# A change to a kernel

A Trainium2 kernel in raw Bass. Each change is traced through the code before it is run; then its result is given, and at the end why.

## The inputs

From the reference program:

~~~python
kernel_name = 'mk_adaln_ffn_d1_seqx_r8_0ed05b'
~~~

The reference program's inputs, by name, type and shape:

~~~text
x: float32 [2, 512, 128]
cond_512: float32 [2, 64]
L0_cond_down_project: float32 [128, 32]
L0_cond_down_gamma: float32 [64, 32]
L0_cond_down_beta: float32 [64, 32]
L0_cond_up_project: float32 [32, 128]
L0_cond_up_gamma: float32 [64, 128]
L0_cond_up_beta: float32 [64, 128]
L0_ffn_gate_W: float32 [8, 128]
L0_ffn_w1_e: float32 [8, 128, 512]
L0_ffn_w3_e: float32 [8, 128, 512]
L0_ffn_w2_e: float32 [8, 512, 128]
L0_ffn_w1_s: float32 [8, 128, 64]
L0_ffn_w3_s: float32 [8, 128, 64]
L0_ffn_w2_s: float32 [8, 64, 128]
~~~

## The kernel

This version passes the check below. Parts that the changes do not touch are left out, as marked.

~~~python
from contextlib import ExitStack
import concourse.bass as bass
from concourse import mybir
F32 = mybir.dt.float32
F32R = mybir.dt.float32r
BF16 = mybir.dt.bfloat16
I32 = mybir.dt.int32
U32 = mybir.dt.uint32
ALU = mybir.AluOpType
ACT = mybir.ActivationFunctionType
AX = mybir.AxisListType.X
P = 128
TOPK = 2
RING = 4
AHEAD = 3
RAW = 3
def build(nc, x_cols, params, w13, w2, out, B):
    D, T = x_cols.shape
    S = T // B
    TT = T // P
    TB = S // P
    E = w13.shape[1] - 1
    F = w13.shape[2] // 2
    FC = F // P
    H = 32
    C = 64
    SHARED = E
    UNITS = B * FC
    NT = TOPK * TT + E - 1
    NTP = NT + NT % 2
    PAIRS = TOPK * TT
    ALPHA = 0.5
    GATE_SHARED = ALPHA / E
    MODS = 2 * H + 2 * D
    AT_MODS, AT_COND, AT_DOWN, AT_UP = 0, MODS, MODS + B, MODS + B + H
    AT_GATE = AT_UP + D
    assert D == P and S == F == 512 and UNITS == 8 and NT == 23 and AT_GATE + E == params.shape[1]
    with ExitStack() as ctx:
        def sb(name, shape, dt=F32):
            return ctx.enter_context(nc.sbuf_tensor(name, shape, dt))
        def psum(name, shape, dt=F32):
            return ctx.enter_context(nc.psum_tensor(name, shape, dt))
        def sem(name):
            return ctx.enter_context(nc.semaphore(name))
        x2_rows = nc.dram_tensor("x2_rows", [T, 2 * D], F32R, kind="Internal").ap()
        sum_b = nc.dram_tensor("sum_b", [T + P, D], F32, kind="Internal").ap()
        sums = [out, sum_b]
        raw = sb("raw", [P, RAW, 3 * F])
        w13_hi = sb("w13_hi", [P, E + 1, 2 * F], F32R)
        w13_lo = sb("w13_lo", [P, E + 1, 2 * F], F32R)
        w2_parts = sb("w2_parts", [P, E + 1, FC, 2, D], F32R)
        pr = sb("pr", [P, params.shape[1]])
        xT = sb("xT", [P, T])
        cond_wide = sb("cond_wide", [C, B, P])
        w_down = sb("w_down", [P, B, H])
        w_up = sb("w_up", [H, B, D])
        small = sb("small", [P, T])
        inner = small[0:H]
        yT = small[:, 0:S]
        x2T = sb("x2T", [P, T])
        x2h = sb("x2h", [P, T], F32R)
        x2l = sb("x2l", [P, T], F32R)
        x2_parts = sb("x2_parts", [P, TT, 2, D], F32R)
        ident = sb("ident", [P, P])
        ident_r = sb("ident_r", [P, P], F32R)
        zeros = sb("zeros", [P, D])
        warm = sb("warm", [P, 512], BF16)
        desc = sb("desc", [P, E])
        thresholds = sb("thresholds", [P, TT])
        tile_iota = sb("tile_iota", [P, NTP])
        slot_iota = sb("slot_iota", [P, P])
        token_iota = sb("token_iota", [P, TT])
        dump_row = sb("dump_row", [P, 1])
        before = sb("before", [P, P], BF16)
# ... lines 75 to 80 left out
        chosen = sb("chosen", [P, TOPK, TT, E])
        sel = sb("sel", [P, TT, E], BF16)
        exps = sb("exps", [P, TT, E])
        exp_second = sb("exp_second", [P, TT])
        total = sb("total", [P, TT])
        gates = sb("gates", [P, TOPK, TT])
        filled = sb("filled", [P, E, TT])
        base = sb("base", [P, 4, 4 + E])
        place = sb("place", [P, TT, E])
        place_of = sb("place_of", [P, TOPK, TT, E])
        pos_f = sb("pos_f", [P, PAIRS])
        pos = sb("pos", [P, PAIRS], I32)
        in_tile = sb("in_tile", [P, PAIRS], I32)
        tile_at = sb("tile_at", [P, PAIRS], I32)
        hot_slot = sb("hot_slot", [P, PAIRS, P], F32R)
        hot_tile = sb("hot_tile", [P, PAIRS, NTP])
        payload = sb("payload", [P, PAIRS, 3], F32R)
        spread = sb("spread", [P, PAIRS, 3, NTP], F32R)
# ... lines 99 to 113 left out
        y = small[:, S + 2 * D:S + 4 * D].rearrange("p (s d) -> p s d", s=2)
        shared_rows = x2T[:].rearrange("p (j d) -> p j d", d=D)
        gu = psum("gu", [P, 4, 512])
        hT = psum("hT", [P, 2, 512])
        px = psum("px", [P, 512])
        py = psum("py", [P, 512])
        params_in, x_in = sem("params_in"), sem("x_in")
        raw_in = [sem(f"raw_in{r}") for r in range(RAW)]
        consts, consts_step, warm_ready = sem("consts"), sem("consts_step"), sem("warm_ready")
        hi_done = sem("hi_done")
        lo_vector, lo_pool = sem("lo_vector"), sem("lo_pool")
        cond_ready, mods_done, scaled = sem("cond_ready"), sem("mods_done"), sem("scaled")
        down_ready, up_ready = sem("down_ready"), sem("up_ready")
        inner_done, relu_done, adapted = sem("inner_done"), sem("relu_done"), sem("adapted")
        x2_done, x2h_done, x2l_done = sem("x2_done"), sem("x2h_done"), sem("x2l_done")
        rows_turned, rows_done, x2_stored = sem("rows_turned"), sem("rows_done"), sem("x2_stored")
        step_done = sem("step_done")
        logits_done, below_done, second_done, exps_done = (
            sem("logits_done"), sem("below_done"), sem("second_done"), sem("exps_done"))
        sel_done, places_done, hot_done, dispatched = (
            sem("sel_done"), sem("places_done"), sem("hot_done"), sem("dispatched"))
        src_ready, dst_ready, experts_ready = sem("src_ready"), sem("dst_ready"), sem("experts_ready")
        g_done, u_done, silu_done, h_done = sem("g_done"), sem("u_done"), sem("silu_done"), sem("h_done")
        hh_done, hl_done = sem("hh_done"), sem("hl_done")
        unit_added = sem("unit_added")
        yT_copied, y_turned, shared_done = sem("yT_copied"), sem("y_turned"), sem("shared_done")
        gathered = [sem(f"gathered{r}") for r in range(RING)]
        scattered = [sem(f"scattered{s}") for s in range(2)]
# ... lines 142 to 145 left out
        def expert_at(n):
            return SHARED if n == 0 else n - 1
        def lo_count(n):
            if n in LO_ON_POOL:
                return lo_pool, 2 * (LO_ON_POOL.index(n) + 1)
            return lo_vector, 2 * sum(m not in LO_ON_POOL for m in range(n + 1))
        def w2_raw(r):
            return raw[:, r, 2 * F:3 * F].rearrange("p (c d) -> p c d", c=FC)
        def tile_loop(eng, first, last, step):
            rounds = (last - first + 1) // RING
            with eng.Fori(0, rounds) as i:
                for k in range(RING):
                    step(RING * i + (first + k), i + (first + k) // RING, (first + k) % RING)
            for t in range(first + RING * rounds, last + 1):
                step(t, t // RING, t % RING)
        @block.sync
        def _(sp):
            sp.dma_start(pr[:], params).then_inc(params_in, 16)
            sp.dma_start(xT[:], x_cols).then_inc(x_in, 16)
            for n in range(E + 1):
                e, r = expert_at(n), n % RAW
                if n >= RAW:
                    split_by, count = lo_count(n - RAW)
                    sp.wait_ge(split_by, count)
                sp.dma_start(raw[:, r, 0:2 * F], w13[:, e]).then_inc(raw_in[r], 16)
                sp.dma_start(raw[:, r, 2 * F:3 * F], w2[:, e]).then_inc(raw_in[r], 16)
                if n == 2:
                    sp.wait_ge(consts, 1)
                    sp.dma_start(out[T:T + P], zeros[:]).then_inc(zeros_set, 16)
                    sp.dma_start(sum_b.rearrange("(a p) d -> p a d", p=P),
                                 zeros[:].unsqueeze(1).to_broadcast([P, TT + 1, D])).then_inc(zeros_set, 16)
                if n in (STORE_AFTER, STORE_AFTER + 1):
                    b = n - STORE_AFTER
                    sp.wait_ge(rows_done, b + 1)
                    sp.dma_start(x2_rows.rearrange("(j p) d -> p j d", p=P)[:, TB * b:TB * b + TB].bitcast(F32),
                                 x2_parts[:, TB * b:TB * b + TB].rearrange("p j k d -> p j (k d)").bitcast(F32)
                                 ).then_inc(x2_stored, 16)
            for b in range(B):
                sp.wait_ge(shared_done, b + 1)
                sp.dma_start(out[S * b:S * b + S].rearrange("(j p) d -> p j d", p=P),
                             shared_rows[:, TB * b:TB * b + TB]).then_inc(sums_set, 16)
            sp.wait_ge(sums_set, 16 * B)
            sp.wait_ge(zeros_set, 16 * 2)
            sp.wait_ge(x2_stored, 16 * B)
        @block.gpsimd
        def _(pool):
            nc.gpsimd.memset(warm[:], 0.0).then_inc(warm_ready, 1)
            nc.gpsimd.memset(ident[:], 0.0).then_inc(consts_step, 1)
            nc.gpsimd.memset(before[:], 0.0).then_inc(consts_step, 1)
            nc.gpsimd.memset(ones[:], 1.0).then_inc(consts_step, 1)
            pool.wait_ge(consts_step, 3)
            nc.gpsimd.affine_select(out=ident[:], in_=ident[:], compare_op=ALU.not_equal, fill=1.0,
                                    base=0, pattern=[[-1, P]], channel_multiplier=1).then_inc(consts_step, 1)
            nc.gpsimd.affine_select(out=before[:], in_=before[:], compare_op=ALU.is_ge, fill=1.0,
                                    base=0, pattern=[[-1, P]], channel_multiplier=1).then_inc(consts_step, 1)
            pool.wait_ge(consts_step, 5)
            nc.gpsimd.tensor_copy(ident_r[:], ident[:]).then_inc(consts_step, 1)
            for ap, pattern, start, per_partition in (
                (desc[:], [[-1, E]], E, 0),
                (thresholds[:], [[P, TT]], 0, 0),
                (tile_iota[:], [[1, NTP]], 0, 0),
                (slot_iota[:], [[1, P]], 0, 0),
                (token_iota[:], [[P, TT]], 1, 1),
                (dump_row[:], [[0, 1]], T + 1, 1),
            ):
                nc.gpsimd.iota(ap, pattern=pattern, base=start, channel_multiplier=per_partition,
                               allow_small_or_imprecise_dtypes=True).then_inc(consts_step, 1)
            nc.gpsimd.memset(zeros[:], 0.0).then_inc(consts_step, 1)
            pool.wait_ge(consts_step, 13)
            nc.gpsimd.memset(thresholds[:, 0:1], -1.0).then_inc(consts, 1)
            def weights_lo(n, part):
                e, r = expert_at(n), n % RAW
                pool.wait_ge(hi_done, n + 1)
                if part == 0:
                    nc.gpsimd.tensor_tensor(w13_lo[:, e], raw[:, r, 0:2 * F], w13_hi[:, e].bitcast(F32),
                                            ALU.subtract).then_inc(lo_pool, 1)
                else:
                    nc.gpsimd.tensor_tensor(w2_parts[:, e, :, 1], w2_raw(r), w2_parts[:, e, :, 0].bitcast(F32),
                                            ALU.subtract).then_inc(lo_pool, 1)
            def unit_lo(u):
                pool.wait_ge(hh_done, u + 1)
                nc.gpsimd.tensor_tensor(hl[:, u % 2], h[:, u % 2], hh[:, u % 2].bitcast(F32),
                                        ALU.subtract).then_inc(hl_done, 1)
            for n in LO_ON_POOL:
                weights_lo(n, 0)
# ... lines 231 to 233 left out
            def gather(t):
                if t >= RING:
                    pool.wait_ge(xT_done, t - RING + 1)
                nc.gpsimd.indirect_dma_start(
                    out=xg[:, t % RING], out_offset=None, in_=x2_rows,
                    in_offset=bass.IndirectOffsetOnAxis(ap=src_idx[:, t:t + 1], axis=0),
                ).then_inc(gathered[t % RING], 16)
            def scatter_add(t):
                pool.wait_ge(y_out, t + 1)
                if t >= 2:
                    pool.wait_ge(scattered[t % 2], 16 * (t // 2))
                nc.gpsimd.indirect_dma_start(
                    out=sums[t % 2], out_offset=bass.IndirectOffsetOnAxis(ap=dst_idx[:, t:t + 1], axis=0),
                    in_=y[:, t % 2], in_offset=None, compute_op=ALU.add,
                ).then_inc(scattered[t % 2], 16)
            pool.wait_ge(x2_stored, 16 * B)
            pool.wait_ge(src_ready, 1)
            for t in range(RING):
                gather(t)
                if FIRST_GATHERS + t < UNITS:
                    unit_lo(FIRST_GATHERS + t)
            for u in range(FIRST_GATHERS + RING, UNITS):
                unit_lo(u)
            pool.wait_ge(dst_ready, 1)
            pool.wait_ge(zeros_set, 16 * 2)
            pool.wait_ge(sums_set, 16 * B)
            for t in range(RING, RING + AHEAD):
                gather(t)
            for t in range(NT):
                if t + RING + AHEAD < NT:
                    gather(t + RING + AHEAD)
                scatter_add(t)
            pool.wait_ge(scattered[0], 16 * ((NT + 1) // 2))
            pool.wait_ge(scattered[1], 16 * (NT // 2))
            pool.dma_start(out[0:T], sum_b[0:T], accum_op=ALU.add,
                           max_dma_last_dim=8192).then_inc(merged, 16)
            pool.wait_ge(merged, 16)
        @block.scalar
        def _(act):
            def weights_hi(n):
                e, r = expert_at(n), n % RAW
                act.wait_ge(raw_in[r], 32 * (n // RAW + 1))
                nc.scalar.activation(w13_hi[:, e], raw[:, r, 0:2 * F], ACT.Copy)
                nc.scalar.activation(w2_parts[:, e, :, 0], w2_raw(r), ACT.Copy).then_inc(hi_done, 1)
            def silu_g(n, s):
                act.wait_ge(g_done, n + 1)
                nc.scalar.activation(silu[:, s], gu[:, s], ACT.Silu).then_inc(silu_done, 1)
            def rows_out(b):
                act.wait_ge(rows_turned, b + 1)
                nc.scalar.activation(x2_parts[:, TB * b:TB * b + TB].rearrange("p j k d -> p (j k d)"),
                                     hT[:].rearrange("p k c -> p (k c)"), ACT.Copy).then_inc(rows_done, 1)
            def unit_hi(u):
                act.wait_ge(h_done, u + 1)
                if u >= 2:
                    act.wait_ge(unit_added, u - 1)
                nc.scalar.activation(hh[:, u % 2], h[:, u % 2], ACT.Copy).then_inc(hh_done, 1)
            def shared_out(b):
                act.wait_ge(y_turned, b + 1)
                nc.scalar.activation(shared_rows[:, TB * b:TB * b + TB].rearrange("p j d -> p (j d)"), py[:],
                                     ACT.Copy).then_inc(shared_done, 1)
            weights_hi(0)
            weights_hi(1)
            for b in range(B):
                act.wait_ge(inner_done, b + 1)
                nc.scalar.activation(inner[:, S * b:S * b + S], gu[0:H, 2 + b], ACT.Relu).then_inc(relu_done, 1)
            for b in range(B):
                act.wait_ge(x2_done, b + 1)
                nc.scalar.activation(x2h[:, S * b:S * b + S], x2T[:, S * b:S * b + S], ACT.Copy).then_inc(x2h_done, 1)
            weights_hi(2)
            rows_out(0)
            act.wait_ge(second_done, 1)
            nc.scalar.activation(exps[:], below[:, 0], ACT.Exp).then_inc(exps_done, 1)
            nc.scalar.activation(exp_second[:], top[:, 1], ACT.Exp).then_inc(exps_done, 1)
            silu_g(0, 0)
            rows_out(1)
            for u in range(1, UNITS):
                silu_g(u, u % 2)
                unit_hi(u - 1)
                if u in (1, 3, 4):
                    weights_hi((3, 0, 4, 5)[u - 1])
                if u == FC + 2:
                    shared_out(0)
            def split_x(t, s):
                act.wait_ge(xT_done, t + 1)
                nc.scalar.activation(xs[:, s].rearrange("p k q -> p (k q)"), px[:, 0:2 * P],
                                     ACT.Copy).then_inc(xs_done, 1)
            def split_h(t, s):
                act.wait_ge(hT_done, t + 1)
                nc.scalar.activation(hh[:, s], hT[:, s], ACT.Copy).then_inc(hh_done, 1)
            def y_first(t, s):
                act.wait_ge(y_done, t + 1)
                nc.scalar.activation(y_main[:, s], py[:, 0:D], ACT.Copy).then_inc(y_main_done, 1)
            unit_hi(UNITS - 1)
            split_x(0, 0)
            def step(t, turn, r):
                s = r % 2
                silu_g(UNITS + t, s)
                split_x(t + 1, 1 - s)
                if not isinstance(t, int) or t >= 1:
                    split_h(t - 1, 1 - s)
                if not isinstance(t, int) or t >= 2:
                    y_first(t - 2, s)
# ... lines 336 to 346 left out
            y_first(NT - 2, (NT - 2) % 2)
            y_first(NT - 1, (NT - 1) % 2)
        @block.vector
        def _(dve):
            tt, ts, stt = nc.vector.tensor_tensor, nc.vector.tensor_scalar, nc.vector.scalar_tensor_tensor
            reduce = nc.vector.tensor_reduce
            steps = [0]
            def step_on(ins, wait=True):
                steps[0] += 1
                ins.then_inc(step_done, 1)
                if wait:
                    dve.wait_ge(step_done, steps[0])
            def wide(a):
                return a.unsqueeze(2).to_broadcast([P, TT, E])
            def weights_lo(n):
                e, r = expert_at(n), n % RAW
                dve.wait_ge(hi_done, n + 1)
                tt(w13_lo[:, e], raw[:, r, 0:2 * F], w13_hi[:, e].bitcast(F32), ALU.subtract).then_inc(lo_vector, 1)
                tt(w2_parts[:, e, :, 1], w2_raw(r), w2_parts[:, e, :, 0].bitcast(F32),
                   ALU.subtract).then_inc(lo_vector, 1)
            def unit_mix(u):
                dve.wait_ge(u_done, u + 1)
                dve.wait_ge(silu_done, u + 1)
                if u >= 2:
                    dve.wait_ge(hl_done, u - 1)
                stt(h[:, u % 2], silu[:, u % 2], GATE_SHARED, gu[:, 2 + u % 2], ALU.mult, ALU.mult).then_inc(h_done, 1)
            def yT_out(b):
                dve.wait_ge(unit_added, FC * (b + 1))
                if b:
                    dve.wait_ge(y_turned, b)
                tt(yT, hT[:, 0], xT[:, S * b:S * b + S], ALU.add).then_inc(yT_copied, 1)
            dve.wait_ge(params_in, 16)
            nc.vector.tensor_copy(cond_wide[:], pr[0:C, AT_COND:AT_COND + B].unsqueeze(2).to_broadcast([C, B, P])
                                  ).then_inc(cond_ready, 1)
            dve.wait_ge(mods_done, 1)
            tt(w_down[:], gu[:, 0:2, 0:H], pr[:, AT_DOWN:AT_DOWN + H].unsqueeze(1).to_broadcast([P, B, H]),
               ALU.mult).then_inc(scaled, 1)
            tt(w_up[:], gu[0:H, 0:2, 2 * H:2 * H + D], pr[0:H, AT_UP:AT_UP + D].unsqueeze(1).to_broadcast([H, B, D]),
               ALU.mult).then_inc(scaled, 1)
            dve.wait_ge(scaled, 1)
            tt(w_down[:], w_down[:], gu[:, 0:2, H:2 * H], ALU.add).then_inc(down_ready, 1)
            dve.wait_ge(scaled, 2)
            tt(w_up[:], w_up[:], gu[0:H, 0:2, 2 * H + D:2 * H + 2 * D], ALU.add).then_inc(up_ready, 1)
            step_on(nc.vector.memset(base[:], 0.0), wait=False)
            weights_lo(1)
            dve.wait_ge(x_in, 16)
            for b in range(B):
                dve.wait_ge(adapted, b + 1)
                tt(x2T[:, S * b:S * b + S], hT[:, b], xT[:, S * b:S * b + S], ALU.add).then_inc(x2_done, 1)
            for b in range(B):
                dve.wait_ge(x2h_done, b + 1)
                tt(x2l[:, S * b:S * b + S], x2T[:, S * b:S * b + S], x2h[:, S * b:S * b + S].bitcast(F32),
                   ALU.subtract).then_inc(x2l_done, 1)
            dve.wait_ge(consts, 1)
            desc_w = desc[:].unsqueeze(1).to_broadcast([P, TT, E])
            def pick(k, logits, signal):
                step_on(reduce(top[:, k], logits, AX, ALU.max))
                tt(below[:, k], logits, wide(top[:, k]), ALU.subtract).then_inc(signal, 1)
                dve.wait_ge(signal, 1)
                step_on(stt(cand[:], below[:, k], 0.0, desc_w, ALU.is_equal, ALU.mult))
                step_on(reduce(best[:], cand[:], AX, ALU.max))
                step_on(tt(chosen[:, k], cand[:], wide(best[:]), ALU.is_equal))
            dve.wait_ge(logits_done, 1)
            pick(0, px[:, 0:TT * E].rearrange("p (j e) -> p j e", e=E), below_done)
            step_on(stt(left[:], chosen[:, 0], -1e30, below[:, 0], ALU.mult, ALU.add))
            pick(1, left[:], second_done)
            tt(sel[:], chosen[:, 0], chosen[:, 1], ALU.add).then_inc(sel_done, 1)
            unit_mix(0)
            dve.wait_ge(exps_done, 1)
            step_on(reduce(total[:], exps[:], AX, ALU.add))
            step_on(nc.vector.reciprocal(gates[:, 0], total[:]))
            dve.wait_ge(exps_done, 2)
            step_on(tt(gates[:, 1], gates[:, 0], exp_second[:], ALU.mult))
            step_on(ts(gates[:], gates[:], 1.0 - ALPHA, None, ALU.mult))
            dve.wait_ge(places_done, 1)
            step_on(tt(filled[:], px[:, TT * E:TT * E + E].unsqueeze(2).to_broadcast([P, E, TT]),
                       thresholds[:].unsqueeze(1).to_broadcast([P, E, TT]), ALU.is_gt))
            step_on(reduce(base[:, 0, 4:], filled[:], AX, ALU.add))
            for k, by in enumerate((1, 2, 4)):
                step_on(tt(base[:, k + 1, 4:], base[:, k, 4:], base[:, k, 4 - by:4 - by + E], ALU.add))
            unit_mix(1)
            step_on(stt(place[:], base[:, 3, 3:3 + E].unsqueeze(1).to_broadcast([P, TT, E]), float(P),
                        px[:, 0:TT * E].rearrange("p (j e) -> p j e", e=E), ALU.mult, ALU.add))
            step_on(tt(place_of[:], chosen[:], place[:].unsqueeze(1).to_broadcast([P, TOPK, TT, E]), ALU.mult))
            step_on(reduce(pos_f[:], place_of[:].rearrange("p k j e -> p (k j) e"), AX, ALU.add))
            step_on(nc.vector.tensor_copy(pos[:], pos_f[:]))
            step_on(ts(in_tile[:], pos[:], P - 1, None, ALU.bitwise_and), wait=False)
            step_on(ts(tile_at[:], pos[:], P.bit_length() - 1, None, ALU.logical_shift_right))
            step_on(tt(hot_tile[:], tile_at[:].unsqueeze(2).to_broadcast([P, PAIRS, NTP]),
                       tile_iota[:].unsqueeze(1).to_broadcast([P, PAIRS, NTP]), ALU.is_equal), wait=False)
            for k in range(TOPK):
                step_on(nc.vector.tensor_copy(payload[:, TT * k:TT * k + TT, 0], token_iota[:]), wait=False)
            flat_gates = gates[:].rearrange("p k j -> p (k j)")
            step_on(nc.vector.tensor_copy(payload[:, :, 1], flat_gates))
            step_on(tt(payload[:, :, 2], flat_gates, payload[:, :, 1].bitcast(F32), ALU.subtract))
            unit_mix(2)
            step_on(tt(spread[:], hot_tile[:].unsqueeze(2).to_broadcast([P, PAIRS, 3, NTP]),
                       payload[:].bitcast(F32).unsqueeze(3).to_broadcast([P, PAIRS, 3, NTP]), ALU.mult), wait=False)
            for k in range(TOPK):
                tt(hot_slot[:, TT * k:TT * k + TT], in_tile[:, TT * k:TT * k + TT].unsqueeze(2).to_broadcast([P, TT, P]),
                   slot_iota[:].unsqueeze(1).to_broadcast([P, TT, P]), ALU.is_equal).then_inc(hot_done, 1)
                if k == 0:
                    unit_mix(3)
            step_on(tt(passed[:], tile_iota[:].unsqueeze(2).to_broadcast([P, NTP, E]),
                       base[:, 3, 4:].unsqueeze(1).to_broadcast([P, NTP, E]), ALU.is_ge))
            step_on(reduce(expert_of[:], passed[:], AX, ALU.add))
            ts(tile_expert[:], expert_of[:], float(E - 1), None, ALU.min).then_inc(experts_ready, 1)
            unit_mix(4)
            dve.wait_ge(dispatched, 1)
            step_on(nc.vector.tensor_copy(slot_info[:], px[:, 0:3 * NTP].rearrange("p (c t) -> p c t", c=3)))
            ts(src_idx[:], slot_info[:, 0], -1.0, 0.0, ALU.add, ALU.max).then_inc(src_ready, 1)
            step_on(tt(slot_gate[:], slot_info[:, 1], slot_info[:, 2], ALU.add), wait=False)
            step_on(ts(empty[:], slot_info[:, 0], 0.0, dump_row[:, 0:1], ALU.is_equal, ALU.mult))
            stt(dst_idx[:], slot_info[:, 0], -1.0, empty[:], ALU.add, ALU.add).then_inc(dst_ready, 1)
            unit_mix(5)
            yT_out(0)
            weights_lo(3)
            unit_mix(6)
            weights_lo(4)
            unit_mix(7)
            weights_lo(5)
            def mix(t, s):
                dve.wait_ge(u_done, UNITS + t + 1)
                dve.wait_ge(silu_done, UNITS + t + 1)
                stt(h[:, s], silu[:, s], slot_gate[:, bass.ds(t, 1)], gu[:, 2 + s], ALU.mult,
                    ALU.mult).then_inc(h_done, 1)
            def split_h(t, s):
                dve.wait_ge(hh_done, UNITS + t + 1)
                tt(hl[:, s], hT[:, s], hh[:, s].bitcast(F32), ALU.subtract).then_inc(hl_done, 1)
            def y_rows(t, s, sent):
                dve.wait_ge(y_main_done, t + 1)
                if sent is not None:
                    dve.wait_ge(scattered[s], 16 * sent)
                tt(y[:, s], y_main[:, s], py[:, D:2 * D], ALU.add).then_inc(y_out, 1)
            yT_out(1)
            def step(t, turn, r):
                s = r % 2
                mix(t, s)
                if not isinstance(t, int) or t >= 1:
                    split_h(t - 1, 1 - s)
                if not isinstance(t, int) or t >= 4:
                    y_rows(t - 2, s, RING // 2 * turn + r // 2 - 1)
                elif t >= 2:
                    y_rows(t - 2, s, None)
# ... lines 491 to 499 left out
        def _(pe):
            mm = nc.tensor.matmul
            pe.wait_ge(warm_ready, 1)
            for _ in range(WARM):
                mm(py[:], warm[:, 0:P], warm[:], start=True, stop=True)
            pe.wait_ge(cond_ready, 1)
            for b in range(B):
                i = mm(gu[:, b, 0:MODS], cond_wide[:, b], pr[0:C, AT_MODS:AT_MODS + MODS], start=True, stop=True)
            i.then_inc(mods_done, 1)
            pe.wait_ge(x_in, 16)
            pe.wait_ge(down_ready, 1)
            for b in range(B):
                mm(gu[0:H, 2 + b], w_down[:, b], xT[:, S * b:S * b + S], start=True, stop=True).then_inc(inner_done, 1)
            pe.wait_ge(up_ready, 1)
            for b in range(B):
                pe.wait_ge(relu_done, b + 1)
                mm(hT[:, b], w_up[:, b], inner[:, S * b:S * b + S], start=True, stop=True).then_inc(adapted, 1)
            for j in range(TT):
                pe.wait_ge(x2_done, j // TB + 1)
                i = mm(px[:, E * j:E * j + E], x2T[:, P * j:P * j + P], pr[:, AT_GATE:AT_GATE + E],
                       start=True, stop=True)
            i.then_inc(logits_done, 1)
            def unit1(u):
                b, c, s = u // FC, u % FC, u % 2
                pe.wait_ge(x2l_done, b + 1)
                if u >= 2:
                    pe.wait_ge(h_done, u - 1)
                tokens = slice(S * b, S * b + S)
                for part, done in ((0, g_done), (1, u_done)):
                    cols = slice(F * part + P * c, F * part + P * c + P)
                    acc = gu[:, 2 * part + s]
                    mm(acc, w13_hi[:, SHARED, cols], x2h[:, tokens], start=True, stop=False)
                    mm(acc, w13_hi[:, SHARED, cols], x2l[:, tokens], start=False, stop=False)
                    mm(acc, w13_lo[:, SHARED, cols], x2h[:, tokens], start=False, stop=True).then_inc(done, 1)
            def unit2(u):
                b, c, s = u // FC, u % FC, u % 2
                pe.wait_ge(hl_done, u + 1)
                if u == FC:
                    pe.wait_ge(yT_copied, 1)
                hi, lo = w2_parts[:, SHARED, c, 0], w2_parts[:, SHARED, c, 1]
                mm(hT[:, 0], hi, hh[:, s], start=(c == 0), stop=False)
                mm(hT[:, 0], lo, hh[:, s], start=False, stop=False)
                mm(hT[:, 0], hi, hl[:, s], start=False, stop=(c == FC - 1)).then_inc(unit_added, 1)
            def turn_y(b):
                pe.wait_ge(yT_copied, b + 1)
                if b:
                    pe.wait_ge(shared_done, b)
                for j in range(TB):
                    i = nc.tensor.transpose(py[:, P * j:P * j + P], yT[:, P * j:P * j + P], ident[:])
                i.then_inc(y_turned, 1)
            def turn_rows(b):
                pe.wait_ge(x2l_done, b + 1)
                if b:
                    pe.wait_ge(rows_done, b)
                for j in range(TB):
                    for k, part in enumerate((x2h, x2l)):
                        i = nc.tensor.transpose(
                            hT[:, j // 2, 256 * (j % 2) + P * k:256 * (j % 2) + P * k + P].bitcast(F32R),
                            part[:, S * b + P * j:S * b + P * j + P], ident_r[:])
                i.then_inc(rows_turned, 1)
# ... lines 560 to 569 left out
            for j in range(TT):
                i = mm(px[:, TT * E:TT * E + E], ones[:], sel[:, j], start=(j == 0), stop=(j == TT - 1))
            i.then_inc(places_done, 1)
            turn_rows(1)
            unit1(1)
# ... lines 575 to 594 left out
            def transpose_x(t, turn, r):
                pe.wait_ge(gathered[r], 16 * (turn + 1))
                for k in range(2):
                    i = nc.tensor.transpose(px[:, P * k:P * k + P].bitcast(F32R), xg[:, r, P * k:P * k + P], ident_r[:])
                i.then_inc(xT_done, 1)
            expert = [pe.alloc_register(f"expert{r}") for r in range(RING)]
            def load_expert(t, r):
                pe.reg_load(expert[r], tile_expert[0:1, bass.ds(t, 1)])
            def layer1(t, r, load=True):
                e, s = pe.snap(expert[r], min_val=0, max_val=E), r % 2
                pe.wait_ge(xs_done, t + 1)
                for part, done in ((0, g_done), (1, u_done)):
                    if part and load:
                        load_expert(t + 1, (r + 1) % RING)
                    acc = gu[:, 2 * part + s]
                    cols = slice(part * F, part * F + F)
                    mm(acc, xs[:, s, 0], w13_hi[:, bass.ds(e, 1), cols], start=True, stop=False)
                    mm(acc, xs[:, s, 0], w13_lo[:, bass.ds(e, 1), cols], start=False, stop=False)
                    mm(acc, xs[:, s, 1], w13_hi[:, bass.ds(e, 1), cols], start=False, stop=True).then_inc(done, 1)
            def transpose_h(t, s):
                pe.wait_ge(h_done, UNITS + t + 1)
                for c in range(FC):
                    i = nc.tensor.transpose(hT[:, s, P * c:P * c + P], h[:, s, P * c:P * c + P], ident[:])
                i.then_inc(hT_done, 1)
            def layer2(t, r, first=False):
                e, s = pe.snap(expert[r], min_val=0, max_val=E), r % 2
                pe.wait_ge(hl_done, UNITS + t + 1)
                if first:
                    pe.wait_ge(shared_done, B)
                else:
                    pe.wait_ge(y_out, t)
                for c in range(FC):
                    f = slice(P * c, P * c + P)
                    mm(py[:, 0:2 * D], hh[:, s, f],
                       w2_parts[:, bass.ds(e, 1), c].rearrange("p e k d -> p (e k d)"), start=(c == 0), stop=False)
                    i = mm(py[:, 0:D], hl[:, s, f],
                           w2_parts[:, bass.ds(e, 1), c, 0].rearrange("p e d -> p (e d)"),
                           start=False, stop=(c == FC - 1))
                i.then_inc(y_done, 1)
            def step(t, turn, r):
                layer1(t, r)
                if not isinstance(t, int) or t >= 1:
                    transpose_x(t + 1, turn + (r + 1) // RING, (r + 1) % RING)
                    transpose_h(t - 1, (r + 1) % 2)
                if not isinstance(t, int) or t >= 2:
                    layer2(t - 2, (r + 2) % RING, first=isinstance(t, int) and t == 2)
# ... lines 641 to 655 left out
            tile_loop(pe, LOOP_FROM, NT - 2, step)
            layer1(NT - 1, (NT - 1) % RING, load=False)
            transpose_h(NT - 2, (NT - 2) % 2)
            layer2(NT - 3, (NT - 3) % RING)
            transpose_h(NT - 1, (NT - 1) % 2)
            layer2(NT - 2, (NT - 2) % RING)
            layer2(NT - 1, (NT - 1) % RING)
WARM = 12
STORE_AFTER = 4
FIRST_GATHERS = 5
LOOP_FROM = 6
LO_ON_POOL = (0, 2)
def kernel(**inputs):
    import numpy as np
    import concourse.bacc as bacc
    from concourse.bass_utils import run_bass_kernel_spmd
    given = {k: np.asarray(v) for k, v in inputs.items()}
    x = given["x"]
    B, S, D = x.shape
    E, _, F = given["L0_ffn_w1_e"].shape
    w1_s, w3_s, w2_s = (given["L0_ffn_" + n] for n in ("w1_s", "w3_s", "w2_s"))
    w1 = np.concatenate([given["L0_ffn_w1_e"].transpose(1, 0, 2), w1_s.transpose(1, 0, 2).reshape(D, 1, F)], axis=1)
    w3 = np.concatenate([given["L0_ffn_w3_e"].transpose(1, 0, 2), w3_s.transpose(1, 0, 2).reshape(D, 1, F)], axis=1)
    w2 = np.concatenate([given["L0_ffn_w2_e"], w2_s.reshape(1, F, D)], axis=0)
    small = [np.concatenate([given["L0_cond_" + n] for n in ("down_gamma", "down_beta", "up_gamma", "up_beta")], axis=1),
             given["cond_512"].T, given["L0_cond_down_project"], given["L0_cond_up_project"], given["L0_ffn_gate_W"].T]
    params = np.concatenate([np.pad(a, ((0, 128 - a.shape[0]), (0, 0))) for a in small], axis=1)
    laid = {
        "x_cols": x.reshape(B * S, D).T,
        "params": params,
        "w13": np.concatenate([w1, w3], axis=2),
        "w2": w2.reshape(E + 1, F // 128, 128, D).transpose(2, 0, 1, 3).reshape(128, E + 1, F // 128 * D),
    }
    nc = bacc.Bacc("TRN2", target_bir_lowering=False, num_devices=1)
    arrays, args = {}, []
    for name, a in laid.items():
        a = np.ascontiguousarray(a)
        arrays["in_" + name] = a
        args.append(nc.dram_tensor("in_" + name, a.shape, mybir.dt.from_np(a.dtype), kind="ExternalInput").ap())
    args.append(nc.dram_tensor("out_0", (B * S + 128, D), F32, kind="ExternalOutput").ap())
    build(nc, *args, B)
    result = run_bass_kernel_spmd(nc, [arrays], core_ids=[0]).results[0]["out_0"]
    return result[:B * S].reshape(B, S, D)
~~~

## The check

Each version is built for the chip and then run in the instruction-level simulator with its race detector on. The run must end, and the outputs must be finite and agree with the reference within bounds. A version can fail by a data race, a semaphore race, a deadlock, NaN or inf, wrong values, a read of memory that it has not written, or a refusal by the build. The simulator fills memory that was never written with NaN and refuses most reads of bytes that still belong to an earlier tile.

## Change 1, to the kernel above

~~~diff
--- before.py
+++ after.py
@@ -61,6 +61,7 @@
         x2h = sb("x2h", [P, T], F32R)
         x2l = sb("x2l", [P, T], F32R)
         x2_parts = sb("x2_parts", [P, TT, 2, D], F32R)
+        gate_parts = sb("gate_parts", [P, 2, E], F32R)
         ident = sb("ident", [P, P])
         ident_r = sb("ident_r", [P, P], F32R)
         zeros = sb("zeros", [P, D])
@@ -118,7 +119,8 @@
         px = psum("px", [P, 512])
         py = psum("py", [P, 512])
         params_in, x_in = sem("params_in"), sem("x_in")
-        raw_in = [sem(f"raw_in{r}") for r in range(RAW)]
+        w13_in = [sem(f"w13_in{r}") for r in range(RAW)]
+        w2_in = [sem(f"w2_in{r}") for r in range(RAW)]
         consts, consts_step, warm_ready = sem("consts"), sem("consts_step"), sem("warm_ready")
         hi_done = sem("hi_done")
         lo_vector, lo_pool = sem("lo_vector"), sem("lo_pool")
@@ -127,7 +129,7 @@
         inner_done, relu_done, adapted = sem("inner_done"), sem("relu_done"), sem("adapted")
         x2_done, x2h_done, x2l_done = sem("x2_done"), sem("x2h_done"), sem("x2l_done")
         rows_turned, rows_done, x2_stored = sem("rows_turned"), sem("rows_done"), sem("x2_stored")
-        step_done = sem("step_done")
+        step_done, gate_done, slot_done = sem("step_done"), sem("gate_done"), sem("slot_done")
         logits_done, below_done, second_done, exps_done = (
             sem("logits_done"), sem("below_done"), sem("second_done"), sem("exps_done"))
         sel_done, places_done, hot_done, dispatched = (
@@ -167,8 +169,8 @@
                 if n >= RAW:
                     split_by, count = lo_count(n - RAW)
                     sp.wait_ge(split_by, count)
-                sp.dma_start(raw[:, r, 0:2 * F], w13[:, e]).then_inc(raw_in[r], 16)
-                sp.dma_start(raw[:, r, 2 * F:3 * F], w2[:, e]).then_inc(raw_in[r], 16)
+                sp.dma_start(raw[:, r, 0:2 * F], w13[:, e]).then_inc(w13_in[r], 16)
+                sp.dma_start(raw[:, r, 2 * F:3 * F], w2[:, e]).then_inc(w2_in[r], 16)
                 if n == 2:
                     sp.wait_ge(consts, 1)
                     sp.dma_start(out[T:T + P], zeros[:]).then_inc(zeros_set, 16)
@@ -212,10 +214,13 @@
                                allow_small_or_imprecise_dtypes=True).then_inc(consts_step, 1)
             nc.gpsimd.memset(zeros[:], 0.0).then_inc(consts_step, 1)
             pool.wait_ge(consts_step, 13)
+            for k in range(TOPK):
+                nc.gpsimd.tensor_copy(payload[:, TT * k:TT * k + TT, 0], token_iota[:]).then_inc(consts_step, 1)
+            pool.wait_ge(consts_step, 15)
             nc.gpsimd.memset(thresholds[:, 0:1], -1.0).then_inc(consts, 1)
             def weights_lo(n, part):
                 e, r = expert_at(n), n % RAW
-                pool.wait_ge(hi_done, n + 1)
+                pool.wait_ge(hi_done, 2 * n + part + 1)
                 if part == 0:
                     nc.gpsimd.tensor_tensor(w13_lo[:, e], raw[:, r, 0:2 * F], w13_hi[:, e].bitcast(F32),
                                             ALU.subtract).then_inc(lo_pool, 1)
@@ -272,8 +277,9 @@
         def _(act):
             def weights_hi(n):
                 e, r = expert_at(n), n % RAW
-                act.wait_ge(raw_in[r], 32 * (n // RAW + 1))
-                nc.scalar.activation(w13_hi[:, e], raw[:, r, 0:2 * F], ACT.Copy)
+                act.wait_ge(w13_in[r], 16 * (n // RAW + 1))
+                nc.scalar.activation(w13_hi[:, e], raw[:, r, 0:2 * F], ACT.Copy).then_inc(hi_done, 1)
+                act.wait_ge(w2_in[r], 16 * (n // RAW + 1))
                 nc.scalar.activation(w2_parts[:, e, :, 0], w2_raw(r), ACT.Copy).then_inc(hi_done, 1)
             def silu_g(n, s):
                 act.wait_ge(g_done, n + 1)
@@ -292,14 +298,10 @@
                 nc.scalar.activation(shared_rows[:, TB * b:TB * b + TB].rearrange("p j d -> p (j d)"), py[:],
                                      ACT.Copy).then_inc(shared_done, 1)
             weights_hi(0)
-            weights_hi(1)
-            for b in range(B):
-                act.wait_ge(inner_done, b + 1)
-                nc.scalar.activation(inner[:, S * b:S * b + S], gu[0:H, 2 + b], ACT.Relu).then_inc(relu_done, 1)
             for b in range(B):
                 act.wait_ge(x2_done, b + 1)
                 nc.scalar.activation(x2h[:, S * b:S * b + S], x2T[:, S * b:S * b + S], ACT.Copy).then_inc(x2h_done, 1)
-            weights_hi(2)
+            weights_hi(1)
             rows_out(0)
             act.wait_ge(second_done, 1)
             nc.scalar.activation(exps[:], below[:, 0], ACT.Exp).then_inc(exps_done, 1)
@@ -309,8 +311,8 @@
             for u in range(1, UNITS):
                 silu_g(u, u % 2)
                 unit_hi(u - 1)
-                if u in (1, 3, 4):
-                    weights_hi((3, 0, 4, 5)[u - 1])
+                if u in HI_AFTER_UNIT:
+                    weights_hi(2 + HI_AFTER_UNIT.index(u))
                 if u == FC + 2:
                     shared_out(0)
             def split_x(t, s):
@@ -350,7 +352,13 @@
         def _(dve):
             tt, ts, stt = nc.vector.tensor_tensor, nc.vector.tensor_scalar, nc.vector.scalar_tensor_tensor
             reduce = nc.vector.tensor_reduce
-            steps = [0]
+            steps, gate_steps, slot_steps = [0], [0], [0]
+            def gate_step(ins):
+                gate_steps[0] += 1
+                ins.then_inc(gate_done, 1)
+            def slot_step(ins):
+                slot_steps[0] += 1
+                ins.then_inc(slot_done, 1)
             def step_on(ins, wait=True):
                 steps[0] += 1
                 ins.then_inc(step_done, 1)
@@ -360,8 +368,9 @@
                 return a.unsqueeze(2).to_broadcast([P, TT, E])
             def weights_lo(n):
                 e, r = expert_at(n), n % RAW
-                dve.wait_ge(hi_done, n + 1)
+                dve.wait_ge(hi_done, 2 * n + 1)
                 tt(w13_lo[:, e], raw[:, r, 0:2 * F], w13_hi[:, e].bitcast(F32), ALU.subtract).then_inc(lo_vector, 1)
+                dve.wait_ge(hi_done, 2 * n + 2)
                 tt(w2_parts[:, e, :, 1], w2_raw(r), w2_parts[:, e, :, 0].bitcast(F32),
                    ALU.subtract).then_inc(lo_vector, 1)
             def unit_mix(u):
@@ -381,14 +390,20 @@
             dve.wait_ge(mods_done, 1)
             tt(w_down[:], gu[:, 0:2, 0:H], pr[:, AT_DOWN:AT_DOWN + H].unsqueeze(1).to_broadcast([P, B, H]),
                ALU.mult).then_inc(scaled, 1)
+            step_on(nc.vector.memset(base[:], 0.0), wait=False)
+            dve.wait_ge(scaled, 1)
+            tt(w_down[:], w_down[:], gu[:, 0:2, H:2 * H], ALU.add).then_inc(down_ready, 1)
+            step_on(nc.vector.tensor_copy(gate_parts[:, 0], pr[:, AT_GATE:AT_GATE + E]))
+            step_on(tt(gate_parts[:, 1], pr[:, AT_GATE:AT_GATE + E], gate_parts[:, 0].bitcast(F32), ALU.subtract),
+                    wait=False)
+            dve.wait_ge(mods_done, 2)
             tt(w_up[:], gu[0:H, 0:2, 2 * H:2 * H + D], pr[0:H, AT_UP:AT_UP + D].unsqueeze(1).to_broadcast([H, B, D]),
                ALU.mult).then_inc(scaled, 1)
-            dve.wait_ge(scaled, 1)
-            tt(w_down[:], w_down[:], gu[:, 0:2, H:2 * H], ALU.add).then_inc(down_ready, 1)
             dve.wait_ge(scaled, 2)
             tt(w_up[:], w_up[:], gu[0:H, 0:2, 2 * H + D:2 * H + 2 * D], ALU.add).then_inc(up_ready, 1)
-            step_on(nc.vector.memset(base[:], 0.0), wait=False)
-            weights_lo(1)
+            for b in range(B):
+                dve.wait_ge(inner_done, b + 1)
+                ts(inner[:, S * b:S * b + S], gu[0:H, 2 + b], 0.0, None, ALU.max).then_inc(relu_done, 1)
             dve.wait_ge(x_in, 16)
             for b in range(B):
                 dve.wait_ge(adapted, b + 1)
@@ -411,37 +426,52 @@
             step_on(stt(left[:], chosen[:, 0], -1e30, below[:, 0], ALU.mult, ALU.add))
             pick(1, left[:], second_done)
             tt(sel[:], chosen[:, 0], chosen[:, 1], ALU.add).then_inc(sel_done, 1)
+            dve.wait_ge(exps_done, 1)
+            gate_step(reduce(total[:], exps[:], AX, ALU.add))
+            dve.wait_ge(places_done, 1)
+            slot_step(tt(filled[:], px[:, TT * E:TT * E + E].unsqueeze(2).to_broadcast([P, E, TT]),
+                         thresholds[:].unsqueeze(1).to_broadcast([P, E, TT]), ALU.is_gt))
+            dve.wait_ge(gate_done, gate_steps[0])
+            gate_step(nc.vector.reciprocal(total[:], total[:]))
+            dve.wait_ge(slot_done, slot_steps[0])
+            slot_step(reduce(base[:, 0, 4:], filled[:], AX, ALU.add))
+            dve.wait_ge(gate_done, gate_steps[0])
+            gate_step(ts(gates[:, 0], total[:], 1.0 - ALPHA, None, ALU.mult))
+            dve.wait_ge(slot_done, slot_steps[0])
+            slot_step(tt(base[:, 1, 4:], base[:, 0, 4:], base[:, 0, 3:3 + E], ALU.add))
+            dve.wait_ge(exps_done, 2)
+            gate_step(stt(gates[:, 1], total[:], 1.0 - ALPHA, exp_second[:], ALU.mult, ALU.mult))
+            dve.wait_ge(slot_done, slot_steps[0])
+            slot_step(tt(base[:, 2, 4:], base[:, 1, 4:], base[:, 1, 2:2 + E], ALU.add))
+            dve.wait_ge(gate_done, gate_steps[0])
+            flat_gates = gates[:].rearrange("p k j -> p (k j)")
+            gate_step(nc.vector.tensor_copy(payload[:, :, 1], flat_gates))
+            dve.wait_ge(slot_done, slot_steps[0])
+            slot_step(tt(base[:, 3, 4:], base[:, 2, 4:], base[:, 2, 0:E], ALU.add))
+            dve.wait_ge(gate_done, gate_steps[0])
+            gate_step(tt(payload[:, :, 2], flat_gates, payload[:, :, 1].bitcast(F32), ALU.subtract))
+            dve.wait_ge(slot_done, slot_steps[0])
+            slot_step(stt(place[:], base[:, 3, 3:3 + E].unsqueeze(1).to_broadcast([P, TT, E]), float(P),
+                          px[:, 0:TT * E].rearrange("p (j e) -> p j e", e=E), ALU.mult, ALU.add))
             unit_mix(0)
-            dve.wait_ge(exps_done, 1)
-            step_on(reduce(total[:], exps[:], AX, ALU.add))
-            step_on(nc.vector.reciprocal(gates[:, 0], total[:]))
-            dve.wait_ge(exps_done, 2)
-            step_on(tt(gates[:, 1], gates[:, 0], exp_second[:], ALU.mult))
-            step_on(ts(gates[:], gates[:], 1.0 - ALPHA, None, ALU.mult))
-            dve.wait_ge(places_done, 1)
-            step_on(tt(filled[:], px[:, TT * E:TT * E + E].unsqueeze(2).to_broadcast([P, E, TT]),
-                       thresholds[:].unsqueeze(1).to_broadcast([P, E, TT]), ALU.is_gt))
-            step_on(reduce(base[:, 0, 4:], filled[:], AX, ALU.add))
-            for k, by in enumerate((1, 2, 4)):
-                step_on(tt(base[:, k + 1, 4:], base[:, k, 4:], base[:, k, 4 - by:4 - by + E], ALU.add))
+            dve.wait_ge(slot_done, slot_steps[0])
+            slot_step(tt(place_of[:], chosen[:], place[:].unsqueeze(1).to_broadcast([P, TOPK, TT, E]), ALU.mult))
+            dve.wait_ge(slot_done, slot_steps[0])
+            slot_step(reduce(pos_f[:], place_of[:].rearrange("p k j e -> p (k j) e"), AX, ALU.add))
+            dve.wait_ge(slot_done, slot_steps[0])
+            slot_step(nc.vector.tensor_copy(pos[:], pos_f[:]))
+            dve.wait_ge(slot_done, slot_steps[0])
+            slot_step(ts(tile_at[:], pos[:], P.bit_length() - 1, None, ALU.logical_shift_right))
+            slot_step(ts(in_tile[:], pos[:], P - 1, None, ALU.bitwise_and))
             unit_mix(1)
-            step_on(stt(place[:], base[:, 3, 3:3 + E].unsqueeze(1).to_broadcast([P, TT, E]), float(P),
-                        px[:, 0:TT * E].rearrange("p (j e) -> p j e", e=E), ALU.mult, ALU.add))
-            step_on(tt(place_of[:], chosen[:], place[:].unsqueeze(1).to_broadcast([P, TOPK, TT, E]), ALU.mult))
-            step_on(reduce(pos_f[:], place_of[:].rearrange("p k j e -> p (k j) e"), AX, ALU.add))
-            step_on(nc.vector.tensor_copy(pos[:], pos_f[:]))
-            step_on(ts(in_tile[:], pos[:], P - 1, None, ALU.bitwise_and), wait=False)
-            step_on(ts(tile_at[:], pos[:], P.bit_length() - 1, None, ALU.logical_shift_right))
-            step_on(tt(hot_tile[:], tile_at[:].unsqueeze(2).to_broadcast([P, PAIRS, NTP]),
-                       tile_iota[:].unsqueeze(1).to_broadcast([P, PAIRS, NTP]), ALU.is_equal), wait=False)
-            for k in range(TOPK):
-                step_on(nc.vector.tensor_copy(payload[:, TT * k:TT * k + TT, 0], token_iota[:]), wait=False)
-            flat_gates = gates[:].rearrange("p k j -> p (k j)")
-            step_on(nc.vector.tensor_copy(payload[:, :, 1], flat_gates))
-            step_on(tt(payload[:, :, 2], flat_gates, payload[:, :, 1].bitcast(F32), ALU.subtract))
+            dve.wait_ge(slot_done, slot_steps[0])
+            slot_step(tt(hot_tile[:], tile_at[:].unsqueeze(2).to_broadcast([P, PAIRS, NTP]),
+                         tile_iota[:].unsqueeze(1).to_broadcast([P, PAIRS, NTP]), ALU.is_equal))
+            dve.wait_ge(gate_done, gate_steps[0])
+            dve.wait_ge(slot_done, slot_steps[0])
+            slot_step(tt(spread[:], hot_tile[:].unsqueeze(2).to_broadcast([P, PAIRS, 3, NTP]),
+                         payload[:].bitcast(F32).unsqueeze(3).to_broadcast([P, PAIRS, 3, NTP]), ALU.mult))
             unit_mix(2)
-            step_on(tt(spread[:], hot_tile[:].unsqueeze(2).to_broadcast([P, PAIRS, 3, NTP]),
-                       payload[:].bitcast(F32).unsqueeze(3).to_broadcast([P, PAIRS, 3, NTP]), ALU.mult), wait=False)
             for k in range(TOPK):
                 tt(hot_slot[:, TT * k:TT * k + TT], in_tile[:, TT * k:TT * k + TT].unsqueeze(2).to_broadcast([P, TT, P]),
                    slot_iota[:].unsqueeze(1).to_broadcast([P, TT, P]), ALU.is_equal).then_inc(hot_done, 1)
@@ -452,6 +482,7 @@
             step_on(reduce(expert_of[:], passed[:], AX, ALU.add))
             ts(tile_expert[:], expert_of[:], float(E - 1), None, ALU.min).then_inc(experts_ready, 1)
             unit_mix(4)
+            weights_lo(2)
             dve.wait_ge(dispatched, 1)
             step_on(nc.vector.tensor_copy(slot_info[:], px[:, 0:3 * NTP].rearrange("p (c t) -> p c t", c=3)))
             ts(src_idx[:], slot_info[:, 0], -1.0, 0.0, ALU.add, ALU.max).then_inc(src_ready, 1)
@@ -460,10 +491,10 @@
             stt(dst_idx[:], slot_info[:, 0], -1.0, empty[:], ALU.add, ALU.add).then_inc(dst_ready, 1)
             unit_mix(5)
             yT_out(0)
+            unit_mix(6)
             weights_lo(3)
-            unit_mix(6)
+            unit_mix(7)
             weights_lo(4)
-            unit_mix(7)
             weights_lo(5)
             def mix(t, s):
                 dve.wait_ge(u_done, UNITS + t + 1)
@@ -503,9 +534,10 @@
             for _ in range(WARM):
                 mm(py[:], warm[:, 0:P], warm[:], start=True, stop=True)
             pe.wait_ge(cond_ready, 1)
-            for b in range(B):
-                i = mm(gu[:, b, 0:MODS], cond_wide[:, b], pr[0:C, AT_MODS:AT_MODS + MODS], start=True, stop=True)
-            i.then_inc(mods_done, 1)
+            for part in (slice(0, 2 * H), slice(2 * H, MODS)):
+                for b in range(B):
+                    i = mm(gu[:, b, part], cond_wide[:, b], pr[0:C, part], start=True, stop=True)
+                i.then_inc(mods_done, 1)
             pe.wait_ge(x_in, 16)
             pe.wait_ge(down_ready, 1)
             for b in range(B):
@@ -515,9 +547,11 @@
                 pe.wait_ge(relu_done, b + 1)
                 mm(hT[:, b], w_up[:, b], inner[:, S * b:S * b + S], start=True, stop=True).then_inc(adapted, 1)
             for j in range(TT):
-                pe.wait_ge(x2_done, j // TB + 1)
-                i = mm(px[:, E * j:E * j + E], x2T[:, P * j:P * j + P], pr[:, AT_GATE:AT_GATE + E],
-                       start=True, stop=True)
+                logits, rows = px[:, E * j:E * j + E], slice(P * j, P * j + P)
+                pe.wait_ge(x2l_done, j // TB + 1)
+                mm(logits, x2h[:, rows], gate_parts[:, 0], start=True, stop=False)
+                mm(logits, x2h[:, rows], gate_parts[:, 1], start=False, stop=False)
+                i = mm(logits, x2l[:, rows], gate_parts[:, 0], start=False, stop=True)
             i.then_inc(logits_done, 1)
             def unit1(u):
                 b, c, s = u // FC, u % FC, u % 2
@@ -660,11 +694,12 @@
             transpose_h(NT - 1, (NT - 1) % 2)
             layer2(NT - 2, (NT - 2) % RING)
             layer2(NT - 1, (NT - 1) % RING)
-WARM = 12
+WARM = 6
+HI_AFTER_UNIT = (1, 2, 3, 4)
 STORE_AFTER = 4
 FIRST_GATHERS = 5
 LOOP_FROM = 6
-LO_ON_POOL = (0, 2)
+LO_ON_POOL = (0, 1)
 def kernel(**inputs):
     import numpy as np
     import concourse.bacc as bacc
~~~

### Trace

1. The hunks in order.
 - New SBUF tensor `gate_parts` [128, 2, 8] F32R.
 - `raw_in[r]` splits into `w13_in[r]` and `w2_in[r]`. New semaphores are `gate_done` and `slot_done`.
 - SP signals the two weight loads separately.
 - Pool writes `payload[..., 0]`, and `consts_step` grows from 13 to 15. Pool `weights_lo` waits on `hi_done` at `2 * n + part + 1`.
 - ACT `weights_hi` increments `hi_done` twice. The Relu leaves ACT, `weights_hi(1)` moves later, and `weights_hi(2..5)` run after units 1 to 4.
 - DVE gets helpers `gate_step` and `slot_step`, new `hi_done` counts, a reordered prologue with waits on `mods_done` 1 and 2, the gate split, and max with 0 for Relu.
 - DVE interleaves the gate and slot chains, adds `weights_lo(2)`, and reorders the last units.
 - PE writes `gu[:, 0:2]` in two column parts with two increments. Logits become three F32R products into `px`.
 - `WARM` becomes 6 and `LO_ON_POOL` becomes (0, 1).

2. Sizes. T = 1024, TT = 8, and NT = 16 + E - 1 = 23 gives E = 8, so n runs 0 to 8. `gate_parts` adds 64 bytes per partition, which is small.

3. Weight loads. For n = 0, 3, 6 in slot 0, each new semaphore reaches 16, 32, 48. The wait is `16 * (n // RAW + 1)`, the same values. Is there a semaphore shared by two loads in flight? The load for n = 3 is issued only after `lo_count(0)` is met, which needs `hi_done`, which follows both loads of n = 0. Each semaphore now carries one load at a time, so a full 16 means landed data.

4. `hi_done` after n is 2n + 2. Part 0 waits for 2n + 1 and part 1 for 2n + 2, on both engines. For n = 0 that is 1 and 2; for n = 5, 11 and 12. ACT issues in order 0, 1, 2, ..., 5, and `HI_AFTER_UNIT.index(u)` gives n = 2, 3, 4, 5. The counts match. The order of later weights and the expert-phase waits are in left-out lines.

5. Can raw slot reuse deadlock? n = 3 needs `lo_pool` 2, n = 4 needs `lo_pool` 4, and n = 5 needs `lo_vector` 2, from DVE `weights_lo(2)` after `unit_mix(4)`. ACT blocks in `weights_hi(5)` at u = 4, but has already issued `silu_g(4)` and `unit_hi(3)`. `unit_mix(4)` needs `silu_done` 5 and `hl_done` 3; Pool has `unit_lo` work for early units before it waits on `x2_stored`. SP's n = 4 store needs only `rows_done` 1. DVE then reaches `weights_lo(2)`, needing `hi_done` 6, supplied at u = 1. No cycle appears in the printed lines.

6. Pool constants. Increments are 3 + 2 + 1 + 6 + 1 = 13, then two copies make 15. `token_iota` is complete after the wait for 13. The copies land before `consts` rises, and DVE waits on `consts` before routing, so `payload[..., 0]` is written before `spread` reads it. Operands are all SBUF, legal for Pool.

7. Prologue on PE. The new code is `for part in (slice(0, 2 * H), slice(2 * H, MODS))` with `for b in range(B)` inside, and `i.then_inc(mods_done, 1)` per part. With H = 32 and D = 128, MODS = 320. The four matmuls are:
 - bank 0 of `gu`, columns 0:64
 - bank 1, columns 0:64, with increment to 1
 - bank 0, columns 64:320
 - bank 1, columns 64:320, with increment to 2

 Each `gu[:, b]` is 512 fp32, exactly one 2 KiB bank. The second part's `start=True` clears bits, not data, so the values in 0:64 survive.

8. Prologue on DVE. After `dve.wait_ge(mods_done, 1)` comes `tt(w_down[:], gu[:, 0:2, 0:H], ...)`, a read of banks 0 and 1 on all 128 partitions. After `scaled` 1 comes a second read, `gu[:, 0:2, H:2 * H]`. Does anything hold PE's third and fourth matmuls until these reads end? Between the increment to 1 and the third matmul there is no `pe.wait_ge`; the next PE wait is on `x_in`, after all four. Does DVE wait for the fourth? `dve.wait_ge(mods_done, 2)` stands only before `w_up`. So PE writes banks 0 and 1 while DVE may read them, in all four quadrants. The columns are disjoint, but the Trainium skill's PSUM page says TensorE-write against VectorE access in one bank and quadrant collides even at disjoint columns, and is not arbitrated. Previously a single increment after both whole-width matmuls preceded every read. This is an unordered bank conflict.

9. Timing of that pair. PE has 2 matmuls of 256 fp32 columns queued directly behind the signalling one. DVE is already waiting for `mods_done`, and its read begins as the signal arrives. The overlap is likely as well as permitted.

10. Relu on DVE: `ts(inner..., gu[0:H, 2 + b], 0.0, None, ALU.max)` reads bank 2 after `inner_done` 1 while PE may write bank 3. The banks differ. One PSUM input and an fp32 SBUF output are legal. `relu_done` still orders PE's use.

11. `gate_parts[:, 0]` is waited for by `step_on` before the subtract. The subtract is not waited for on DVE, but PE reads `gate_parts` only after `x2l_done`, from much later DVE instructions that follow further waits on PE. `px` logits take x2h·hi, x2h·lo, x2l·hi; the dropped lo·lo term is tiny, as in `unit1`. Each j's start clears bits only after the previous j group has finished.

12. Gate chain: `total` is `gate_done` 1, reciprocal waits for 1, `ts` waits for 2, `stt` reads `total` and `exp_second` after `exps_done` 2, and the payload copy waits for 4. The subtract waits for 5 and `spread` for 6. The values are 0.5/total and 0.5·exp_second/total, as before.

13. Slot chain: `filled` 1, base rows 2 to 5, `place` 6, each with a wait for its predecessor; shifts 1, 2, 4 read `3:3+E`, `2:2+E`, `0:E`. `tile_at` and `in_tile` both follow `pos`, and both are waited for before `hot_tile`. `px` is read by `place` before the later dispatch signal `hot_done`. `unit_mix(0)` now follows `places_done`; the printed PE order puts `unit1(1)` after places, while the lines just before are left out.

14. Weighing. The splits, counts and chains close. The fault met first is in step 8: `gu` banks 0 and 1 are written by PE's second part with no order against DVE's two `w_down` reads. It comes near the start, before routing. The forecast is a PSUM bank conflict, reported as a data race. The remaining doubt is whether the detector reports disjoint columns of one bank.

Verdict before the run: it fails with a data race (chance of passing: 15 in 100).

### Result

The version failed with a data race.

~~~text
PsumBankConflict: PSUM bank conflict (core 0): DVE READ(gu) and the earlier PE WRITE(gu) both use PSUM bank 0, partitions 0-31, and nothing orders them: the earlier instruction is PE instruction #9 and engine DVE is only synchronized with PE instructions through #8.
Prior Instruction I-890 :  PE Matmult out=[dt.float32@gu_set+64:[[2048, 128], [1, 256]]] in=[dt.float32@pr_set+64:[[490, 64], [1, 256]], dt.float32@cond_wide_set:[[256, 64], [1, 128]]] start_tensor_calc=True stop_tensor_calc=True tile_size=(64, 128) tile_position=(0, 0) 
Current Instruction I-568 : DVE TensorTensor wait:S[mods_done]>=1 out=[dt.float32@w_down_set:[[64, 128], [1, 64]]] in=[dt.float32@gu_set:[[2048, 128], [512, 2], [1, 32]], dt.float32@pr_set+322:[[490, 128], [0, 2], [1, 32]]] op=AluOpType.mult  update:S[scaled]++1
~~~

## Trying a fix

Step 8 found this. PE #9 is the third matmul, columns 64:320 of `gu` bank 0; I-568 is the first `w_down` read, held only by `mods_done` 1, hence through #8. A repair must separate the banks; `hT` is free until `up_ready`, preserving the early start.

~~~diff
--- before.py
+++ after.py
@@ -398,8 +398,8 @@
                     wait=False)
             dve.wait_ge(mods_done, 2)
-            tt(w_up[:], gu[0:H, 0:2, 2 * H:2 * H + D], pr[0:H, AT_UP:AT_UP + D].unsqueeze(1).to_broadcast([H, B, D]),
+            tt(w_up[:], hT[0:H, 0:2, 2 * H:2 * H + D], pr[0:H, AT_UP:AT_UP + D].unsqueeze(1).to_broadcast([H, B, D]),
                ALU.mult).then_inc(scaled, 1)
             dve.wait_ge(scaled, 2)
-            tt(w_up[:], w_up[:], gu[0:H, 0:2, 2 * H + D:2 * H + 2 * D], ALU.add).then_inc(up_ready, 1)
+            tt(w_up[:], w_up[:], hT[0:H, 0:2, 2 * H + D:2 * H + 2 * D], ALU.add).then_inc(up_ready, 1)
             for b in range(B):
                 dve.wait_ge(inner_done, b + 1)
@@ -535,7 +535,7 @@
                 mm(py[:], warm[:, 0:P], warm[:], start=True, stop=True)
             pe.wait_ge(cond_ready, 1)
-            for part in (slice(0, 2 * H), slice(2 * H, MODS)):
+            for mods, part in ((gu, slice(0, 2 * H)), (hT, slice(2 * H, MODS))):
                 for b in range(B):
-                    i = mm(gu[:, b, part], cond_wide[:, b], pr[0:C, part], start=True, stop=True)
+                    i = mm(mods[:, b, part], cond_wide[:, b], pr[0:C, part], start=True, stop=True)
                 i.then_inc(mods_done, 1)
             pe.wait_ge(x_in, 16)
~~~

The second part now fills both `hT` banks while DVE reads `gu`. Both `w_up` reads follow `mods_done` 2, and PE waits for `up_ready` before its adapter product overwrites `hT`. No space or semaphore count changes. The remaining risk is a later fault that this early stop hid, in the weight order or in waits on left-out lines; the printed counts and chains close, so passing is more likely than not. Chance of passing: 80 in 100.

The patched version passed the check.

The run confirms that `hT` separates PE's second part from both `w_down` reads and that no other fault stops this check; the patched version was not run on a chip. The patch cures the fault: it adds no wait, keeps both `mods_done` increments and gives up no part of the change. It tested the remaining hunks together, so none is proven alone. The printed prologue shows no other such pair to mend. Separate banks were not the only possible repair, although the try says "must": PE could instead wait for `down_ready` before its second part, since the last `w_down` read raises it.

## Why change 1 failed

The deciding rule, stated by the message and the Trainium skill's PSUM page, is that two engines must be ordered per bank and quadrant; disjoint columns do not help. Before the change, one increment of `mods_done` after both full-width matmuls came before every DVE read of them.

A chip would be exposed too: when the accesses overlap, the PSUM page reports `PSUM_COLLISION` and mostly wrong data for the reader. Not run on a chip.

The trace in hindsight. Step 8 decided it. The result settles the doubt of step 14: the checker does report disjoint columns of one bank. In step 9, that DVE is already waiting agrees with the printed order, since its wait for `mods_done` stands directly after the copy that raises `cond_ready`; the message rests only on the missing order, not on an overlap in time. Step 5 leans on left-out Pool lines for the early `unit_lo` work, and steps 4 and 13 say that their neighbours are left out. The patched version keeps the split counts, the interleaved chains and the new `px` products unchanged, so in the simulator they ran together without a fault. No second fault was named.

To carry over. When one completion signal is split so that a reader can start on the first part of a PSUM result, check that the matmuls still to come write other banks or other quadrants than the reader's, or that a wait orders them after its reads, since disjoint columns of one bank and quadrant do not separate two engines.
